# A change to a kernel

A Trainium2 kernel in raw Bass. Each change is traced through the code before it is run; then its result is given, and at the end why.

## The inputs

From the reference program:

~~~python
kernel_name = 'mk_gnn_ffn_d1_gnn_r8_321a0a'
~~~

The reference program's inputs, by name, type and shape:

~~~text
x: float32 [6250, 512]
src: int32 [106250]
dst: int32 [106250]
L0_gnn_W_self: float32 [512, 512]
L0_gnn_b_self: float32 [512]
L0_gnn_W_neigh: float32 [512, 512]
L0_gnn_gamma: float32 [512]
L0_gnn_beta: float32 [512]
L0_gnn_alpha: float32 []
L0_ffn_gate_weight: float32 [16, 512]
L0_ffn_w1: float32 [16, 256, 512]
L0_ffn_w2: float32 [16, 512, 256]
~~~

## The kernel

This version passes the check below. Parts that the changes do not touch are left out, as marked.

~~~python
import concourse.bass as bass
from concourse import mybir
from contextlib import ExitStack
P = 128
N, D, EXPERTS, FF = 6250, 512, 16, 256
EDGES = 106250
CHUNKS = D // P
TILES = -(-N // P)
TAIL = N - (TILES - 1) * P
HALF = 4
PARTS = -(-TILES // HALF)
UNROLL = 2 * HALF
ROUNDS = (TILES - 1) // UNROLL
# ... lines 14 to 28 left out
HELD = 14
SUMS = 8
LIST_TILES = 16
SELF_AT = (17, 19, 21, 23, 25)
SLOTS = -(-2 * N // P) + EXPERTS
# ... lines 34 to 39 left out
BLOCKS = -(-TILES // BLOCK)
# ... lines 41 to 44 left out
CREDIT = UNROLL
# ... lines 46 to 51 left out
POS_AT = (6, 0)
assert LATE % BODY == 0 and sum(n for _, n in BATCH) == TILES
assert STEP_REST == 1 and TILES == HALF * (PARTS - 1) + 1 and BODY == HALF
assert HELD - SUMS == RING and SLOTS <= P - 1
assert TILES == UNROLL * ROUNDS + 1 and SLOTS % RING == 0 and BODY * PARTS <= STEPS
# ... lines 57 to 63 left out
    def link(self, ins):
        ins.then_inc(self.sem, 1)
        self.n += 1
        self.eng.wait_ge(self.sem, self.start + self.n)
# ... lines 68 to 75 left out
def pieces_of(rows):
    return PIECES if rows == TAIL else ((0, rows),)
def build(nc, x, src, dst, w_self, b_self, w_neigh, gamma, beta, alpha, gate_t, w1_t, w2_t, out):
# ... lines 79 to 84 left out
    with ctx:
# ... lines 86 to 89 left out
        def sb(name, shape, dt=f32):
            return ctx.enter_context(nc.sbuf_tensor(name, shape, dt))
        table = nc.dram_tensor("table", [N, 2 * D], f16).ap()
        x1_d = nc.dram_tensor("x1_d", [TILES * P, D], f32).ap()
        x2_d = nc.dram_tensor("x2_d", [1 + N, 2 * D], f16).ap()
        w1s_d = nc.dram_tensor("w1s_d", [EXPERTS * P, 2 * CHUNKS * FF], f16).ap()
        max_d = nc.dram_tensor("max_d", [1, P], f32).ap()
        spare = nc.dram_tensor("spare", [16 * GRING, 2 * D], f16).ap()
        slots = sb("slots", [P, TILES, D])
        slots16 = slots[:, :, :].bitcast(f16)
        xt = slots16.rearrange("p t (a c n) -> p t a c n", a=2, c=CHUNKS)
        wparts = sb("wparts", [P, 2, 2, CHUNKS, D], f16)
        wsp, wnp = wparts[:, 0, :, :, :], wparts[:, 1, :, :, :]
        gwp = sb("gwp", [P, 2, CHUNKS, EXPERTS], f16)
        gammab = sb("gammab", [P, D])
        betab = sb("betab", [P, D])
# ... lines 106 to 109 left out
        identb = sb("identb", [P, P], bf16)
        ones = sb("ones", [P, P])
        before = sb("before", [P, EXPERTS + 1])
# ... lines 113 to 126 left out
        means = sb("means", [P, 2, EXPERTS])
# ... lines 128 to 133 left out
        first = sb("first", [P, TILES, EXPERTS], bf16)
        second = sb("second", [P, TILES, EXPERTS], bf16)
        top = sb("top", [P, 2, TILES])
        stats = sb("stats", [P, UNROLL, 6])
        mv = sb("mv", [P, 2 * UNROLL, 2])
        var = sb("var", [P, UNROLL])
        guess = sb("guess", [P, UNROLL])
        fix = sb("fix", [P, UNROLL])
        gs = sb("gs", [P, UNROLL])
        gb = sb("gb", [P, UNROLL])
# ... lines 144 to 147 left out
        WORK = 17920
        work = sb("work", [P, WORK])
        place = [0]
        def cut(words, start=None):
            if start is not None:
                place[0] = start
            a = place[0]
            place[0] += words
            assert place[0] <= WORK, place[0]
            return work[:, a:a + words]
        xin = cut(UNROLL * D, 0).rearrange("p (b n) -> p b n", b=UNROLL)
        xs = cut(HALF * D).rearrange("p (b n) -> p b n", b=HALF)
        tb = cut(HALF * D).bitcast(f16).rearrange("p (b n) -> p b n", b=HALF)
        BSELF_AT = 14464
        wst = cut((2 * D + EXPERTS) * CHUNKS)
        ws, wn, gw = (wst[:, a * CHUNKS:b * CHUNKS].rearrange("p (c n) -> p c n", c=CHUNKS)
                      for a, b in ((0, D), (D, 2 * D), (2 * D, 2 * D + EXPERTS)))
        assert place[0] <= BSELF_AT
        bself = cut(D, BSELF_AT)
        TABLES = GROUPS * GT + (STEPS + 3) * GT + STEPS + GROUP_CHUNKS * P + TILES
        assert place[0] <= WORK - TABLES
        idx_all = cut(GROUPS * GT, WORK - TABLES).bitcast(i32)
        negd = cut((STEPS + 3) * GT)
        steprow = cut(STEPS).bitcast(i32)
# ... lines 172 to 177 stand in the diff
            b_at[0] += words
            return scratch[:, b_at[0] - words:b_at[0]]
        srci, dsti = (cut_b(GROUP_CHUNKS * GE_EDGES).bitcast(i32).rearrange("p (c e) -> p c e", c=GROUP_CHUNKS) for _ in range(2))
        srcf, dstf = (cut_b(GROUP_CHUNKS * GE_EDGES).rearrange("p (c e) -> p c e", c=GROUP_CHUNKS) for _ in range(2))
        most = cut_b(GROUP_CHUNKS)
        bounds = cut_b(TILES - 1)
        passed = cut_b(GROUP_CHUNKS * (TILES - 1)).rearrange("p (c j) -> p c j", c=GROUP_CHUNKS)
        turnat = cut_b(1)
        kvals = cut_b(STEPS)
        later = cut_b(STEPS)
        jall = cut_b(STEPS)
        tall = cut_b(STEPS)
        clip = cut_b(STEPS)
        hit = cut_b(GROUP_CHUNKS * STEPS).rearrange("p (c k) -> p c k", c=GROUP_CHUNKS)
        upto = cut_b(GROUP_CHUNKS * STEPS).rearrange("p (c k) -> p c k", c=GROUP_CHUNKS)
        fin = cut_b(GROUP_CHUNKS)
        assert b_at[0] <= LIST_TILES * D
        gath = cut(GRING * GT * D, 0).bitcast(f16).rearrange("p (g w n) -> p g w n", g=GRING, w=GT)
        gath_row = gath.rearrange("p g w n -> p (g w n)")
        hot = cut(HOTS * GT * P // 2).bitcast(f16).rearrange("p (h w n) -> p h w n", h=HOTS, w=GT)
        away = cut(2 * GT * P // 2).bitcast(f16).rearrange("p (h w n) -> p h w n", h=2, w=GT)
        xl = cut(2 * D).rearrange("p (b n) -> p b n", b=2)
        hb = cut(D)
        stage = cut(CHUNKS * FF).rearrange("p (c n) -> p c n", c=CHUNKS)
        halved = cut(CHUNKS * FF).bitcast(f16).rearrange("p (c a n) -> p c a n", c=CHUNKS, a=2)
        wall = cut(P)
        assert place[0] <= BSELF_AT
        BT = BATCH[0][1]
        flatw = mixw[:, :, :, :].rearrange("p k t e -> p (k t e)")
        def wide_of(words):
            return words.rearrange("p (t e) -> p t e", e=EXPERTS)
        logit, cand, logit2 = (wide_of(flatw[:, n * BT * EXPERTS:(n + 1) * BT * EXPERTS]) for n in range(3))
        lead = flatw[:, 3 * BT * EXPERTS:3 * BT * EXPERTS + BT]
        mask = wide_of(flatw[:, 0:BT * EXPERTS // 2].bitcast(bf16))
        run = [wide_of(flatw[:, a * BT * EXPERTS // 2:(a + 1) * BT * EXPERTS // 2].bitcast(bf16)) for a in (4, 5)]
        prod = cand
        totals = sb("totals", [P, len(BATCH), EXPERTS], bf16)
        spread_of = slots[:, 0:TILES // 2 + 1, :].rearrange("p t n -> p (t n)").bitcast(f16)
        hots_hi, hots_lo = (spread_of[:, n * 2 * TILES * P:(n + 1) * 2 * TILES * P].rearrange("p (j n) -> p j n", j=2 * TILES)
                            for n in range(2))
        w1 = cut(CHUNKS * EXPERTS * FF, 0).bitcast(f16).rearrange("p (e c a n) -> p e c a n", e=EXPERTS, c=CHUNKS, a=2)
        hid = cut(RING * FF, CHUNKS * EXPERTS * FF).rearrange("p (b n) -> p b n", b=RING)
        old = wparts[:, :, :, :, :].rearrange("p w a c n -> p (w a c n)")
        lists_at = [0]
        def cut_o(words):
            lists_at[0] += words
            assert lists_at[0] <= RING * D
            return old[:, 2 * (lists_at[0] - words):2 * lists_at[0]].bitcast(f32)
        def per_pick(words):
            return words.rearrange("p (k t) -> p k t", k=2)
        posf, hif, lof, lof_less, kb = (per_pick(cut_o(2 * TILES)) for _ in range(5))
        posi, hii, loi = (per_pick(cut_o(2 * TILES).bitcast(i32)) for _ in range(3))
        hi16 = per_pick(cut_o(TILES).bitcast(f16))
        kslot = cut_o(EXPERTS // 2).bitcast(bf16)
        picked = wide_of(cut_o(TILES * EXPERTS // 2).bitcast(bf16))
        met, idxf = cut_o(P), cut_o(P)
        gap = cut_o(2 * P).bitcast(f16).rearrange("p (b n) -> p b n", b=4)
        x2t = old[:, RING * 2 * D:RING * 2 * D + 4 * D].rearrange("p (b a c n) -> p b a c n", b=2, a=2, c=CHUNKS)
        xft = old[:, 0:RING * 2 * D].rearrange("p (b a c n) -> p b a c n", b=RING, a=2, c=CHUNKS)
        xf = slots16[:, TILES - HELD:TILES - SUMS, :]
        sums = slots[:, TILES - SUMS:TILES, :].rearrange("p t (h f) -> p (t h) f", f=FF)
        idx2 = betab[:, 2 * SLOTS:3 * SLOTS].bitcast(i32)
        expk = betab[0:1, SLOTS:2 * SLOTS].bitcast(i32)
        es = sb("es", [P, 8])
# ... lines 242 to 266 stand in the diff
        TURN_AT, DRAFT_AT = 5, 4
        draft = ps[:, DRAFT_AT, :]
        def bank16(b, dt=f16):
            return ps[:, b, :].bitcast(dt)
        s_const, s_edge, s_pad = sem("s_const"), sem("s_edge"), sem("s_pad")
        s_wn, s_w = sem("s_wn"), sem("s_w")
        a_mv = sem("a_mv")
        a_x, a_st = sems("a_x", UNROLL), sems("a_st", HALF)
        a_stat, a_xs, a_t, a_hi, a_lo, a_mm, a_zhi, a_z = [sem(f"a_{n}") for n in ("stat", "xs", "t", "hi", "lo", "mm", "zhi", "z")]
        b_cmp, b_cnt, b_later, b_jb, b_hit, b_fin, b_idx, b_rel, b_row, b_done, b_half = [
            sem(f"b_{n}") for n in ("cmp", "cnt", "later", "jb", "hit", "fin", "idx", "rel", "row", "done", "half")]
        w_max, w_tr, w_diag, w_bc, w_scale, w_hi, w_lo = [sem(f"w_{n}") for n in
                                                          ("max", "tr", "diag", "bc", "scale", "hi", "lo")]
        v_max, v_all, v_hi, v_split, v_st, v_ld, v_w1 = [sem(f"v_{n}") for n in ("max", "all", "hi", "split", "st", "ld", "w1")]
        c_g = sems("c_g", GRING)
        c_step, c_away, c_hot, c_ev, c_mm, c_self = [sem(f"c_{n}") for n in ("step", "away", "hot", "ev", "mm", "self")]
        d_x, d_st = sems("d_res", 2), sems("d_st", 2)
        d_x1, d_x2, d_t2, d_xt = [sem(f"d_{n}") for n in ("x1", "x2", "t2", "xt")]
        d_lg, d_mask, d_pos, d_x2st, d_zero = [sem(f"d_{n}") for n in ("lg", "mask", "pos", "x2st", "zero")]
        i_row, i_lo, i_low, i_map, i_met, i_turn, i_idx = [sem(f"i_{n}") for n in ("row", "lo", "low", "map", "met", "turn", "idx")]
# ... lines 287 to 289 left out
        f_zero, f_t, f_xt, f_mm, f_pre, f_hid, f_acc = [sem(f"f_{n}") for n in ("zero", "t", "xt", "mm", "pre", "hid", "acc")]
        g_w2 = sems("g_w2", 4)
        g_sum, g_diag, g_y, g_ys, g_rep, g_yst = [sem(f"g_{n}") for n in
                                                               ("sum", "diag", "y", "ys", "rep", "yst")]
        g_ex, g_exd, g_soft, g_mixw, g_rt, g_rts, g_o, g_x, g_out = [sem(f"g_{n}") for n in
                                                                     ("ex", "exd", "soft", "mixw", "rt", "rts", "o", "x", "out")]
        f_back = sem("f_back")
        g_share, g_stack, g_row, g_col, f_late = [sem(n) for n in ("g_share", "g_stack", "g_row", "g_col", "f_late")]
        v_link, r_link, k_link, p_link, q_link = sem("v_link"), sem("r_link"), sem("k_link"), sem("p_link"), sem("q_link")
        def rounds(eng, body):
            with eng.Fori(0, ROUNDS) as it:
                body(it, UNROLL, P)
            body(ROUNDS, 1, TAIL)
        LAST = PARTS - 1
        def steps(eng, body):
            for it in range(PARTS):
                body(it, BODY, True)
            with eng.Fori(PARTS, LATE // BODY) as it:
# ... lines 308 to 311 left out
        def chunks16(a, rows):
            return a.rearrange("p (a c n) -> p a c n", a=2, c=CHUNKS)[:, :, :, 0:rows]
        block = ctx.enter_context(nc.Block())
        @block.sync
        def _(sp):
# ... lines 317 to 320 left out
            def load_x(i):
                r = rows_of(i)
                if i >= UNROLL:
                    sp.wait_ge(a_xs, i - UNROLL + 1)
                sp.dma_start(xin[0:r, i % UNROLL, :], x[i * P:i * P + r, :]).then_inc(a_x[i % UNROLL], 16)
# ... lines 326 to 346 left out
            for i in range(HALF, UNROLL):
                load_x(i)
            for i in range(TILES + 2):
                if i + UNROLL < TILES:
                    load_x(i + UNROLL)
                if i >= 2:
                    store_table(i - 2)
            def load_res(it, b, rows=P):
# ... lines 355 to 357 left out
                sp.dma_start(xl[0:rows, b % 2, :], x[ds((HALF * it + b) * P, rows), :]).then_inc(d_x[b % 2], 16)
# ... lines 359 to 362 left out
            def store_x1(it, b, rows=P):
                sp.wait_ge(d_x1, HALF * it + b + 1)
                sp.dma_start(x1_d[ds((HALF * it + b) * P, rows), :], xl[0:rows, b % 2, :]).then_inc(d_st[b % 2], 16)
# ... lines 366 to 375 left out
            def store_x2(it, b, rows=P):
# ... lines 377 to 381 left out
                sp.dma_start(x2_d[ds(j * P + 1, rows), :].unsqueeze(1), slots16[0:rows, ds(j, 1), :]).then_inc(d_x2st, 16)
# ... lines 383 to 402 left out
            with sp.Fori(0, EXPERTS // HALF) as it:
# ... lines 404 to 407 left out
            sp.dma_start(wall[:, :], max_d.to_broadcast([P, P])).then_inc(v_all, 16)
            gnn(EXPERTS // HALF)
            with sp.Fori(SPLIT_AT // HALF, (SPLIT_AT + EXPERTS) // HALF) as it:
                gnn(it, split=True)
            with sp.Fori((SPLIT_AT + EXPERTS) // HALF, LAST - 1) as it:
                gnn(it)
            gnn(LAST - 1, then_tail=True)
            def load_w1s(e):
                sp.dma_start(w1[:, e, :, :, :].rearrange("p c a n -> p (c a n)"), w1s_d[e * P:(e + 1) * P, :]).then_inc(v_w1, 16)
            sp.wait_ge(v_st, 16 * (1 + EXPERTS))
            sp.wait_ge(c_step, HOTS + STEPS)
            sp.wait_ge(c_away, STEPS)
            sp.wait_ge(c_hot, STEPS)
            for e in list(range(9)) + [12, 13, 15]:
                load_w1s(e)
            store_x1(LAST, 0, TAIL)
            store_x2(LAST, 0, TAIL)
            for b in range(2):
                sp.wait_ge(d_st[b], 16 * (1 + len(range(b, TILES, 2))))
            for e in (9, 10, 11, 14):
                load_w1s(e)
# ... lines 429 to 435 stand in the diff
                    sp.wait_ge(f_mm, through)
                    sp.nop(nofuse=True)
                else:
                    sp.wait_ge(f_mm, SLOTS + RING)
                sp.dma_start(w2[:, e, :, :], w2_t[e, :, :].rearrange("(c p) n -> p c n", p=P)).then_inc(g_w2[e // 4], 16)
            sp.wait_ge(d_lg, TILES)
# ... lines 442 to 461 stand in the diff
                    sp.wait_ge(g_x, ready(i))
                    for a, m in pieces_of(rows):
                        sp.dma_start(out[ds(i * P + a, m), :], slots[a:a + m, ds(i, 1), :]).then_inc(g_out, 16)
            rounds(sp, store_out)
            sp.wait_ge(g_out, 16 * (TILES + 1))
        @block.gpsimd
        def _(pool):
            ln = Count(pool, p_link, 0)
            loose = dict(allow_small_or_imprecise_dtypes=True)
            pool.memset(srci[:, GROUP_CHUNKS - 1, :], 0).then_inc(s_pad, 1)
            pool.memset(dsti[:, GROUP_CHUNKS - 1, :], -1).then_inc(s_pad, 1)
            pool.memset(ones[:, :], 1.0)
            ln.link(pool.memset(ones16[:, :], 1.0))
            pool.memset(mv[:, :, :], 1.0)
            pool.iota(iota_row[:, :], pattern=[[1, P]], base=0, channel_multiplier=0, **loose)
            pool.iota(iota_p[:, :], pattern=[[P, GROUP_CHUNKS]], base=0, channel_multiplier=1, **loose)
            ln.link(pool.affine_select(out=ident[:, :], in_=ones[:, :], compare_op=ALU.is_equal, fill=0.0, base=0,
                                       pattern=[[-1, P]], channel_multiplier=1))
            pool.iota(bounds[:, :], pattern=[[P, TILES - 1]], base=P, channel_multiplier=0, **loose)
# ... lines 481 to 483 left out
            pool.memset(zero[:, :], 0.0)
            pool.memset(top[:, :, :], 0.0)
            pool.memset(first[:, :, :], 0.0)
# ... lines 487 to 493 left out
            pool.tensor_copy(identb[:, :], ident[:, :])
# ... lines 495 to 522 left out
            for to, what in ((ws[:, :, :], w_self.rearrange("(c p) n -> p c n", p=P)),
                             (gw[:, :, :], gate_t.rearrange("(c p) n -> p c n", p=P)),
                             (bself[:, :], b_self.to_broadcast([P, D])), (alphab[:, :], alpha.to_broadcast([P, 1])),
                             (gammab[:, :], gamma.to_broadcast([P, D])), (betab[:, :], beta.to_broadcast([P, D]))):
                pool.dma_start(to, what).then_inc(s_w, 16)
            pool.wait_ge(s_const, 2)
            for n, s in enumerate(c_g):
                pool.dma_start(spare[16 * n:16 * (n + 1), :],
                               zero[16 * n:16 * (n + 1), :].bitcast(f16)).then_inc(s, 16 * GT)
            pool.dma_start(x2_d[0:1, :], zero[0:1, :].bitcast(f16)).then_inc(d_zero, 16)
            for q in range(1, PARTS):
                scales_of(q)
            for b in range(HALF):
                pool.wait_ge(a_st[b], 16 * (len(range(b, TILES, HALF)) + (b == 0)))
            pool.wait_ge(b_done, 1)
            for s in c_g:
                pool.wait_ge(s, 16 * GT)
            for g in range(GROUPS):
                if g >= GRING:
                    at = pool.value_load(finrow[0:1, g - GRING:g - GRING + 1], min_val=HOTS + 1, max_val=HOTS + STEPS)
                    pool.wait_ge(c_step, at)
                    pool.nop(nofuse=True)
                for w in range(GT):
                    t = GT * g + w
                    pool.indirect_dma_start(
                        out=gath[:, g % GRING, w, :], out_offset=None, in_=table[:, :],
                        in_offset=bass.IndirectOffsetOnAxis(ap=idx_all[:, t:t + 1], axis=0)).then_inc(c_g[g % GRING], 16)
            pool.wait_ge(d_zero, 16)
            pool.wait_ge(d_t2, TILES)
# ... lines 552 to 558 stand in the diff
                if k == 10:
                    lq.link(pool.memset(rep[:, :], 0.0))
                if k in (14, 18, 22, 26):
                    j = (k - 14) // 4
                    lq.link(pool.affine_select(out=rep.rearrange("p (a e) -> p a e", a=8), in_=rep.rearrange("p (a e) -> p a e", a=8),
                                               compare_op=ALU.not_equal, fill=1.0, base=j - 4 * 32 * j,
                                               pattern=[[0, 8], [-1, EXPERTS]], channel_multiplier=4))
                if k == 30:
                    lq.link(pool.memset(same[:, :, :], 1.0))
                if k == 34:
                    apart = same.rearrange("p (q j) m -> p q j m", j=4)
                    lq.link(pool.affine_select(out=apart, in_=apart, compare_op=ALU.is_equal, fill=0.0, base=0,
                                               pattern=[[1, GROUP4], [0, 4], [-1, 32]], channel_multiplier=0))
                if k == 38:
                    pool.wait_ge(g_soft, 1)
                    lq.link(pool.tensor_tensor(mixw[:, 0, :, :], first[:, :, :], wide(0), ALU.mult))
                if k == 42:
                    lq.link(pool.tensor_tensor(mixw[:, 1, :, :], second[:, :, :], wide(1), ALU.mult))
# ... lines 577 to 597 stand in the diff
                    if b in BY_PE:
                        pool.wait_ge(f_t, len(BY_PE) * it + BY_PE.index(b) + 1)
                    else:
                        pool.wait_ge(f_x[b], 16 * it)
                pool.indirect_dma_start(
                    out=xf[:, b, :], out_offset=None, in_=x2_d[:, :],
                    in_offset=bass.IndirectOffsetOnAxis(ap=idx2[:, k:k + 1], axis=0)).then_inc(f_g[b], 16)
                beside(k)
        @block.scalar
        def _(act):
            act.sem_inc(c_self, 2)
            act.dma_start(wn[:, :, :], w_neigh.rearrange("(c p) n -> p c n", p=P)).then_inc(s_wn, 16)
            def normal(i):
                r, b = rows_of(i), i % UNROLL
                act.wait_ge(a_stat, i // HALF + 1)
                if i >= HALF:
                    act.wait_ge(a_t, i - HALF + 1)
                act.activation(xs[0:r, i % HALF, :], xin[0:r, b, :], ACT.Identity, bias=gb[0:r, b:b + 1],
                               scale=gs[0:r, b:b + 1]).then_inc(a_xs, 1)
            def turned_high(i):
# ... lines 618 to 623 left out
            def neigh_high(i):
# ... lines 625 to 628 left out
                act.activation(tb[0:r, i % HALF, 0:D], ps[0:r, ZBANK + i % 2, :], ACT.Copy, scale=2.0 ** -ZBITS).then_inc(a_zhi, 1)
# ... lines 630 to 663 left out
            def take_self(i):
                rows = rows_of(i)
                act.wait_ge(c_mm, i + 1)
                act.activation(slots[0:rows, i, :], ps[0:rows, 5 + i % 2, :], ACT.Copy,
                               scale=wscale[0:rows, 5:6]).then_inc(c_self, 1)
# ... lines 669 to 704 left out
            def lows(first, last):
                gaps(first)
                gaps(first + 1)
                for n in range(first, last):
# ... lines 709 to 721 left out
            for i in range(TILES - SUMS, TILES):
                cleared = act.copy(slots[:, i, :], zero[:, :])
# ... lines 724 to 747 left out
            with act.Fori(0, SLOTS // RING - 1) as it:
                slots_of(it)
            slots_of(SLOTS // RING - 1, last=True)
            def turned_weights(q):
                n, last_rows = min(4, TILES - 4 * q), rows_of(min(4 * q + 3, TILES - 1))
                wide = (n - 1) * P + last_rows
                act.wait_ge(g_rt, q + 1)
                act.copy(stack[:, 4 * q:4 * q + n, :].rearrange("p t n -> p (t n)")[:, 0:wide],
                         ps[:, TURNED[q % 4], 0:wide]).then_inc(g_rts, 1)
            for q in range(FOURS):
                turned_weights(q)
        @block.tensor
        def _(pe):
# ... lines 761 to 773 left out
            def split_mm(to, left, right, n, start=True):
                last = None
                for c in range(n):
                    for a, w in ((0, 0), (0, 1), (1, 0)):
                        last = pe.matmul(to, left(a, c), right(w, c), start=start and c == 0 and a == 0 and w == 0,
# ... lines 779 to 839 left out
            def side(i):
                rows = rows_of(i)
                pe.wait_ge(c_self, i + 1)
                to = ps[0:rows, 5 + i % 2, :]
                split_mm(to, lambda a, c: xt[:, i, a, c, 0:rows], lambda w, c: wsp[:, w, c, :], CHUNKS).then_inc(c_mm, 1)
# ... lines 845 to 849 left out
            zero16 = zero[:, :].bitcast(f16)
            for b in range(BANKS):
                pe.matmul(ps[:, b, :], zero16[:, 0:P], zero16[:, 0:D], start=True, stop=True, skip_group_check=True)
                pe.matmul(ps[:, BANKS + b, 0:1], zero16[:, 0:P], zero16[:, 0:1], start=True, stop=True, skip_group_check=True)
            def step(it, s):
# ... lines 855 to 858 left out
                bank, at = both & (BANKS - 1), (group & (16 * (GRING - 1))) * (GT * 2 * D // 16)
# ... lines 860 to 863 left out
                for w in range(GT):
                    for half in range(2):
                        pe.matmul(ps[:, ds(bank, 1), :], hot[:, s, w, :], gath_row[:, ds(at + (2 * w + half) * D, D)].unsqueeze(1),
# ... lines 867 to 888 left out
            def place(n):
                count = BATCH[n][1]
                wide = count * EXPERTS
                to = ps[:, POS_AT[n], 0:wide]
                pe.wait_ge(d_mask, n + 1)
                pe.matmul(to, before16[:, :], mask[:, 0:count, :].rearrange("p b e -> p (b e)"), start=True, stop=False)
                if n:
                    pe.matmul(to, ones16[:, :], totals[:, n - 1, :].unsqueeze(1).to_broadcast([P, count, EXPERTS]),
                              start=False, stop=False)
                last = pe.matmul(to, ones16[:, :], run[1][:, 0:count, :].rearrange("p b e -> p (b e)"), start=False, stop=True)
                last.then_inc(d_pos, 1)
            def body(it, n, sides, late=False):
                for s in range(n):
# ... lines 902 to 909 left out
                    if late and k == STEPS - 3:
                        place(0)
# ... lines 912 to 915 left out
            place(1)
# ... lines 917 to 921 left out
            pe.matmul(ps[:, 3, 128:128 + SLOTS], ones[0:EXPERTS + 1, :], reach[:, :], start=True, stop=True).then_inc(e_list, 1)
            pe.matmul(ps[:, 4, :], zero16[:, 0:P], zero16[:, 0:D], start=True, stop=True, skip_group_check=True)
            pe.wait_ge(i_low, 2 * len(LOW_ACT[0]))
            for turn_no, n in enumerate(MAP_ORDER):
# ... lines 926 to 928 left out
                for j in range(n * MAPPED, (n + 1) * MAPPED):
                    block = j % TILES // BLOCK
                    last = pe.matmul(ps[:, 4, block * SLOTS:(block + 1) * SLOTS], hots_lo[:, j, :], hots_hi[:, j, 0:SLOTS],
# ... lines 932 to 935 left out
            def hidden(it, b):
# ... lines 937 to 943 left out
                for c in range(CHUNKS):
# ... lines 945 to 947 left out
                    last = pe.matmul(ps[:, HBANK + b, FF:2 * FF].unsqueeze(1), xft[:, b, 1, c, :], high,
# ... lines 949 to 953 left out
                pe.wait_ge(f_xt, len(BY_PE) * (it + 1) + n - 1)
                for j in range(2 * CHUNKS):
                    last = pe.transpose(bank16(6 + n % 2)[:, j * P:(j + 1) * P], xf[:, b, j * P:(j + 1) * P], identh[:, :])
                last.then_inc(f_t, 1)
            def slots_of(it, last=False):
                for b in range(RING):
                    hidden(it, b)
                    for t in AHEAD_OF[b]:
                        if t < RING:
                            turn(it, t)
                        elif not last:
                            turn(it + 1, t - RING)
            turn(0, 0)
            turn(0, 1)
            with pe.Fori(0, SLOTS // RING - 1) as it:
                slots_of(it)
            slots_of(SLOTS // RING - 1, last=True)
            def turn_weights(q):
                if q >= 4:
# ... lines 973 to 980 stand in the diff
            for q in range(4):
                turn_weights(q)
            pe.matmul(ps[:, 6, 0:EXPERTS], ones[0:EXPERTS, :], cdiag[:, :], start=True, stop=True).then_inc(g_share, 1)
            pe.wait_ge(f_acc, RING + SLOTS)
            for r in range(2):
                for j in range(4):
                    e = 8 * r + 2 * j
                    last = pe.matmul(ps[32 * j:32 * j + 32, 7, :], same[:, 4 * r, :],
                                     sums[:, e:e + 2, :].rearrange("p a f -> p (a f)"), start=r == 0, stop=r == 1)
            last.then_inc(g_sum, 1)
            for q in range(4, 6):
                turn_weights(q)
            pe.wait_ge(g_row, 1)
# ... lines 994 to 1013 stand in the diff
                for b in range(n):
                    i = UNROLL * it + b
                    pe.wait_ge(g_x, reuse(i, 4))
                    pe.matmul(ps[0:rows, MIX_BANKS[b % 4], :], stack[:, ds(i, 1), 0:rows], ystack[:, :],
                              start=True, stop=True).then_inc(g_o, 1)
            rounds(pe, mix)
        @block.vector
        def _(dve):
            dve.sem_inc(g_x, CREDIT)
            dve.sem_inc(c_ev, BANKS)
            dve.sem_inc(v_max, 1)
            dve.sem_inc(v_split, 1)
            dve.sem_inc(d_x2, 2)
            dve.sem_inc(f_acc, RING)
            dve.sem_inc(f_pre, RING)
            dve.sem_inc(f_xt, len(BY_PE))
            ln = Count(dve, v_link, 0)
            NJ = TILES - 1
            flat = lambda a: a.rearrange("p c n -> p (c n)")
            MAGIC = 0x5f3759df
            def rstd_chain(ln, scale):
                v, g, f = var[:, 0:1], guess[:, 0:1], fix[:, 0:1]
                ln.link(dve.tensor_scalar(g.bitcast(i32), v.bitcast(i32), -0.5, float(MAGIC), ALU.mult, ALU.add))
                for times_three in (3.0, 12.0):
                    ln.link(dve.tensor_scalar(f, g, g, v, ALU.mult, ALU.mult))
                    ln.link(dve.scalar_tensor_tensor(g, f, times_three, g, ALU.subtract, ALU.mult))
# ... lines 1040 to 1042 left out
            def powers(n, bank, to, turns):
# ... lines 1044 to 1054 left out
                dve.tensor_copy(wscale[:, to:to + n], ps[:, bank, 256:256 + n])
                dve.tensor_copy(wscale[:, 4 + to:4 + to + n], ps[:, bank, 256 + n:256 + 2 * n]).then_inc(w_scale, 1)
            def passed_tiles():
# ... lines 1058 to 1064 left out
                dve.tensor_tensor(passed[:, :, :], bounds[:, :].unsqueeze(1).to_broadcast([P, GROUP_CHUNKS, NJ]),
                                  most[:, :].unsqueeze(2).to_broadcast([P, GROUP_CHUNKS, NJ]), ALU.is_gt).then_inc(b_cmp, 1)
# ... lines 1067 to 1075 left out
            def hits():
                dve.wait_ge(b_jb, 1)
                ln.link(dve.tensor_copy(jall[:, :], ps[:, 6, 0:STEPS]))
                ln.link(dve.tensor_tensor(tall[:, :], kvals[:, :], jall[:, :], ALU.subtract))
# ... lines 1080 to 1089 left out
            def distances(half):
# ... lines 1091 to 1093 left out
                dve.scalar_tensor_tensor(negd[:, 0:STEPS * GT].rearrange("p (k w) -> p w k", w=GT)[:, 2 * half:2 * half + 2, :],
                                         jall[:, :].unsqueeze(1).to_broadcast([P, 2, STEPS]), float(P),
                                         ps[:, 4:6, 0:STEPS], ALU.mult, ALU.subtract).then_inc(b_fin if half else b_half, 1)
# ... lines 1097 to 1102 left out
            def stats_of(i):
                r = rows_of(i)
                dve.wait_ge(a_x[i % UNROLL], 16 * (i // UNROLL + 1))
                return dve.bn_stats(stats[0:r, i % HALF, :], xin[0:r, i % UNROLL, :])
# ... lines 1107 to 1115 left out
            def turned_low(i):
                r = rows_of(i)
                dve.wait_ge(a_hi, i + 1)
                dve.tensor_tensor(xt[:, i, 1, :, 0:r], ps[:, XBANKS[i % 3], :].rearrange("p (c n) -> p c n", c=CHUNKS)[:, :, 0:r],
                                  xt[:, i, 0, :, 0:r], ALU.subtract).then_inc(a_lo, 1)
            def neigh_low(i):
                r = rows_of(i)
                dve.wait_ge(a_zhi, i + 1)
                dve.scalar_tensor_tensor(tb[0:r, i % HALF, D:2 * D], ps[0:r, 2 + i % 2, :], 2.0 ** -ZBITS, tb[0:r, i % HALF, 0:D],
                                         ALU.mult, ALU.subtract).then_inc(a_z, 1)
# ... lines 1126 to 1129 left out
            def self_bias():
                dve.wait_ge(w_scale, 2)
                dve.tensor_scalar(alpha_less[:, :], alphab[:, :], 1.0, None, ALU.subtract)
                dve.tensor_scalar(valid[:, :], iota_p[:, 0:1], float(TAIL), None, ALU.is_lt)
                dve.tensor_scalar(nowhere[:, :], iota_p[:, 0:1], float(TAIL), float(NOWHERE), ALU.is_ge, ALU.mult)
            def self_low():
                dve.wait_ge(w_hi, CHUNKS + 1)
                dve.scalar_tensor_tensor(wsp[:, 1, :, :], ws[:, :, :], wscale[:, 1:2], wsp[:, 0, :, :], ALU.mult, ALU.subtract)
                dve.scalar_tensor_tensor(gwp[:, 1, :, :], gw[:, :, :], wscale[:, 2:3], gwp[:, 0, :, :],
                                         ALU.mult, ALU.subtract).then_inc(w_lo, 1)
# ... lines 1140 to 1152 left out
            for c in range(CHUNKS):
                dve.wait_ge(w_hi, c + 1)
                dve.scalar_tensor_tensor(wnp[:, 1, c, :], wn[:, c, :], wscale[:, 0:1], wnp[:, 0, c, :],
                                         ALU.mult, ALU.subtract).then_inc(w_lo, 1)
            turned_low(0)
            for i in range(TILES):
                if i + 1 < TILES:
                    turned_low(i + 1)
                for j in (HALF + 2 * i, HALF + 2 * i + 1) if i < HALF // 2 else ():
                    last = stats_of(j)
                    if j == UNROLL - 1:
# ... lines 1164 to 1166 left out
                for j in (UNROLL + 2 * (i - HALF // 2), UNROLL + 2 * (i - HALF // 2) + 1) if HALF // 2 <= i < HALF else \
                        (i + UNROLL,) if i >= HALF and i + UNROLL < TILES else ():
# ... lines 1169 to 1181 left out
            def gnn(it, b, rows=P, maxima=False, split=False, tail=False, closing=False):
                j, bank = HALF * it + b, (b + 1) % BANKS
                r = slice(0, rows)
# ... lines 1185 to 1190 left out
                slot, share, up1, shift1 = slots[r, ds(j, 1), :], inv[r, ds(j, 1)], rstd1[r, ds(j, 1)], nmr[r, ds(j, 1)]
                mean, unit = norm1[r, 0:1], guess[r, 0:1]
                u, u1 = draft[r, :], draft[r, :].unsqueeze(1)
# ... lines 1194 to 1198 left out
                ln.link(dve.scalar_tensor_tensor(u1, ps[r, bank, :].unsqueeze(1), share, slot, ALU.mult, ALU.add))
# ... lines 1200 to 1211 left out
                ln.link(dve.scalar_tensor_tensor(u, u, mean, gammab[r, :], ALU.subtract, ALU.mult))
# ... lines 1213 to 1220 left out
                hi, lo = slots16[r, ds(j, 1), 0:D], slots16[r, ds(j, 1), D:2 * D]
                dve.tensor_scalar(u, x1, mean, unit, ALU.subtract, ALU.mult)
                ln.link(dve.tensor_scalar(hi, x1.unsqueeze(1), mean, unit, ALU.subtract, ALU.mult))
                dve.tensor_tensor(lo, u1, hi, ALU.subtract).then_inc(d_x2, 1)
# ... lines 1225 to 1228 left out
                if split:
# ... lines 1230 to 1236 left out
                    for h in range(2):
# ... lines 1238 to 1242 left out
                        lo2 = dve.tensor_tensor(halved[:, cs, 1, :], u2, halved[:, cs, 0, :], ALU.subtract)
# ... lines 1244 to 1249 left out
                assert ln.n == LINKS, ln.n
# ... lines 1251 to 1263 left out
            with dve.Fori(0, EXPERTS // HALF) as it:
# ... lines 1265 to 1272 left out
            with dve.Fori(SPLIT_AT // HALF, (SPLIT_AT + EXPERTS) // HALF) as it:
                for b in range(HALF):
                    gnn(it, b, split=True)
            with dve.Fori((SPLIT_AT + EXPERTS) // HALF, LAST - 1) as it:
# ... lines 1277 to 1280 left out
            def route(n):
                t0, tiles = BATCH[n]
                rows = P
                r, m, at = slice(0, rows), slice(0, tiles), slice(t0, t0 + tiles)
# ... lines 1285 to 1287 left out
                wide = lambda a: a.unsqueeze(2).to_broadcast([rows, tiles, EXPERTS])
                over = lambda a: a[r, :].unsqueeze(1).to_broadcast([rows, tiles, EXPERTS])
                bank, col = LOGIT_AT(t0)
                ln.link(dve.tensor_copy(logit[r, m, :], ps[r, bank, col:col + tiles * EXPERTS].rearrange("p (b e) -> p b e", b=tiles)))
                for k, (vals, pickd) in enumerate(((logit, first), (logit2, second))):
# ... lines 1293 to 1300 left out
                    if k == 0:
                        ln.link(dve.scalar_tensor_tensor(logit2[r, m, :], first[r, at, :], -3.0e38, logit[r, m, :],
                                                         ALU.mult, ALU.add))
                masked = dve.tensor_tensor(mask[r, m, :], first[r, at, :], second[r, at, :], ALU.add)
# ... lines 1305 to 1315 left out
                assert now == 1
# ... lines 1317 to 1322 left out
            def rows_to(n):
# ... lines 1324 to 1326 left out
                for k, pickd in enumerate((first, second)):
# ... lines 1328 to 1358 left out
            dve.tensor_tensor(top[:, 1, :], top[:, 1, :], top[:, 0, :], ALU.subtract).then_inc(g_ex, 1)
# ... lines 1360 to 1364 left out
            for k, pickd in enumerate((first, second)):
                ln.link(dve.tensor_tensor(picked, pickd[:, :, :], kslot.unsqueeze(1).to_broadcast([P, TILES, EXPERTS]), ALU.mult))
                ln.link(dve.tensor_reduce(kb[:, k, :], picked, X, ALU.add))
            ln.link(dve.tensor_tensor(hi16, hif, kb, ALU.add))
            dve.tensor_scalar(reach[:, :], iota_row[0:E1, 0:SLOTS], es[0:E1, 2:3], None, ALU.is_ge).then_inc(e_reach, 1)
            flat_hi = hi16.rearrange("p k t -> p (k t)")
            for n in MAP_ORDER:
                some = slice(n * MAPPED, (n + 1) * MAPPED)
                dve.tensor_tensor(hots_hi[:, some, 0:SLOTS], iota16[:, 0:SLOTS].unsqueeze(1).to_broadcast([P, MAPPED, SLOTS]),
                                  flat_hi[:, some].unsqueeze(2).to_broadcast([P, MAPPED, SLOTS]), ALU.is_equal).then_inc(i_lo, 1)
            dve.wait_ge(i_map, 1)
            found = ps[:, 4, 0:BLOCKS * SLOTS].rearrange("p (b s) -> p b s", b=BLOCKS)
            rows = prod.rearrange("p t e -> p (t e)")[:, 0:BLOCKS * SLOTS].rearrange("p (b s) -> p b s", b=BLOCKS)
            ln.link(dve.scalar_tensor_tensor(rows, found, 0.0, block_at[:, :].unsqueeze(2).to_broadcast([P, BLOCKS, SLOTS]),
                                             ALU.is_gt, ALU.mult))
            ln.link(dve.tensor_tensor(rows, rows, found, ALU.add))
            ln.link(dve.tensor_reduce(idxf[:, 0:SLOTS], rows.rearrange("p b s -> p s b"), X, ALU.add))
            dve.tensor_copy(idx2, idxf[:, 0:SLOTS]).then_inc(i_idx, 1)
            dve.wait_ge(e_list, 1)
            dve.tensor_scalar(kend[0:1, :], ps[0:1, 3, 1:EXPERTS + 1], float(RING), None, ALU.add)
            dve.tensor_scalar(expk[0:1, :], ps[0:1, 3, 128:128 + SLOTS], float(EXPERTS), -1.0, ALU.min, ALU.add).then_inc(e_done, 1)
# ... lines 1386 to 1406 left out
            with dve.Fori(0, SLOTS // RING) as it:
                for b in range(RING):
                    halves(it, b)
                    if b:
                        gather(it, b - 1)
                gather(it, RING - 1)
            ln = Count(dve, v_link, count)
            for n, start in enumerate((32, 96, 112)):
                last = dve.tensor_scalar(less[:, n:n + 1], iota_p[:, 0:1], float(start), 1.0 if n == 1 else -1.0, ALU.is_ge, ALU.mult)
            ln.link(last)
            ln.link(dve.tensor_tensor(less[:, 0:1], less[:, 0:1], less[:, 1:2], ALU.add))
            dve.tensor_tensor(less[:, 0:1], less[:, 0:1], less[:, 2:3], ALU.add)
            dve.wait_ge(g_share, 1)
            ln.link(dve.tensor_copy(shares[:, :], ps[:, 6, 0:EXPERTS]))
            dve.wait_ge(g_sum, 1)
            dve.tensor_copy(y16[:, :], ps[:, 7, :]).then_inc(g_row, 1)
            dve.wait_ge(g_col, 1)
            turned_sums = ps[:, 6, :].rearrange("p (m c j r) -> p m c j r", m=2, c=2, j=4)
            by_row = lambda a: a.rearrange("p (r j m) -> p r j m", r=2, j=4)
            for c in range(FF // P):
                last = dve.tensor_tensor(by_row(means[:, c, :]), turned_sums[:, :, c, :, 0:2].rearrange("p m j r -> p r j m"),
# ... lines 1428 to 1435 stand in the diff
            yr, third = ps[:, 5, :], slice(64, 96)
            ln.link(dve.tensor_copy(yhigh, yr))
            ln.link(dve.scalar_tensor_tensor(ystack[:, :], yhigh, less[:, 0:1], yr, ALU.mult, ALU.add))
# ... lines 1439 to 1455 stand in the diff
           L0_ffn_gate_weight, L0_ffn_w1, L0_ffn_w2):
    import numpy as np
    import concourse.bacc as bacc
    from concourse.bass_utils import run_bass_kernel_spmd
    arrays = {
        "x": x, "src": src, "dst": dst,
        "w_self": L0_gnn_W_self, "b_self": np.asarray(L0_gnn_b_self).reshape(1, D), "w_neigh": L0_gnn_W_neigh,
        "gamma": np.asarray(L0_gnn_gamma).reshape(1, D), "beta": np.asarray(L0_gnn_beta).reshape(1, D),
        "alpha": np.asarray(L0_gnn_alpha).reshape(1, 1),
        "gate_t": np.asarray(L0_ffn_gate_weight).T,
        "w1_t": np.asarray(L0_ffn_w1).reshape(EXPERTS, FF, CHUNKS, P).transpose(0, 3, 2, 1).reshape(EXPERTS * P, CHUNKS * FF),
        "w2_t": np.asarray(L0_ffn_w2).transpose(0, 2, 1),
    }
    arrays = {f"in_{n}": np.ascontiguousarray(a) for n, a in arrays.items()}
    nc = bacc.Bacc("TRN2", target_bir_lowering=False, num_devices=1)
    args = [nc.dram_tensor(n, a.shape, mybir.dt.from_np(a.dtype), kind="ExternalInput").ap() for n, a in arrays.items()]
    args.append(nc.dram_tensor("out_x", (N, D), mybir.dt.float32, kind="ExternalOutput").ap())
    build(nc, *args)
    r = run_bass_kernel_spmd(nc, [arrays], core_ids=[0])
    return r.results[0]["out_x"]
~~~

## The check

Each version is built for the chip and then run in the instruction-level simulator with its race detector on. The run must end, and the outputs must be finite and agree with the reference within bounds. A version can fail by a data race, a semaphore race, a deadlock, NaN or inf, wrong values, a read of memory that it has not written, or a refusal by the build. The simulator fills memory that was never written with NaN and refuses most reads of bytes that still belong to an earlier tile.

## Change 1, to the kernel above

~~~diff
--- before.py
+++ after.py
@@ -172,6 +172,7 @@
         finrow = cut(GROUP_CHUNKS * P).bitcast(i32)
         turnrow = cut(TILES).bitcast(i32)
         mixw = sb("mixw", [P, 2, TILES, EXPERTS])
+        zero = sb("zero", [P, D])
         scratch = slots[:, TILES - LIST_TILES:TILES, :].rearrange("p t n -> p (t n)")
         b_at = [0]
         def cut_b(words):
@@ -242,25 +243,23 @@
         block_at = sb("block_at", [P, BLOCKS])
         steps49 = sb("steps49", [EXPERTS, TILES])
         reach = sb("reach", [EXPERTS + 1, SLOTS])
-        erow = gammab[:, 0:4 * SLOTS].rearrange("p (a k) -> p a k", a=4)
         w2 = cut(EXPERTS * 2 * D, 0).rearrange("p (e c n) -> p e c n", e=EXPERTS, c=2)
         yhigh = cut(D // 2).bitcast(bf16)
         ystack, ylow = cut(D // 2).bitcast(bf16), cut(D)
+        assert place[0] <= WORK - D
         STACKED = TILES * 8 * EXPERTS
         MIX_BANKS = (3, 4, 6, 7)
         GROUP4 = EXPERTS // 4
         stack = old[:, 0:STACKED].bitcast(bf16).rearrange("p (t n) -> p t n", t=TILES)
         FOURS = -(-TILES // 4)
-        RAW = 28
-        raw = slots[:, RAW:TILES - HELD, :].rearrange("p t n -> p (t n)")[:, 0:STACKED // 2].bitcast(bf16).rearrange(
-            "p (t n) -> p t n", t=TILES)
+        LOADED = TILES - HELD
+        pair = mixw[:, 1, :, :].rearrange("p t e -> p (t e)").bitcast(bf16).rearrange("p (t w e) -> p t w e", t=TILES, w=2)
         after = old[:, STACKED:STACKED + 2 * 640].bitcast(f32)
         same = after[:, 0:EXPERTS * 32].rearrange("p (e m) -> p e m", e=EXPERTS)
         rep = after[:, EXPERTS * 32:EXPERTS * 32 + P]
-        diag = flatw[:, 0:2 * EXPERTS * 32].rearrange("p (c e m) -> p c e m", c=2, e=EXPERTS)
+        diag = [a[:, :].rearrange("p (e m) -> p e m", e=EXPERTS) for a in (gammab, zero)]
         TURNED = (1, 2, 3, 4)
-        zero = sb("zero", [P, D])
-        y16 = flatw[:, 2 * EXPERTS * 32:2 * EXPERTS * 32 + D]
+        y16 = work[:, WORK - D:WORK]
         ps = ctx.enter_context(nc.psum_tensor("ps", [P, 8, 512], f32))
         HBANK = 0
         XBANKS, ZBANK = (0, 1, 7), 2
@@ -429,7 +428,7 @@
             def load_x1(i, rows):
                 for a, n in pieces_of(rows):
                     sp.dma_start(slots[a:a + n, ds(i, 1), :], x1_d[ds(i * P + a, n), :].unsqueeze(1)).then_inc(
-                        f_back if i < RAW else f_late, 16)
+                        f_back if i < LOADED else f_late, 16)
             def load_w2(e):
                 if e < EXPERTS - 1:
                     through = sp.value_load(kend[0:1, e:e + 1], min_val=RING, max_val=RING + SLOTS)
@@ -442,20 +441,17 @@
             sp.wait_ge(i_map, 1)
             for it in range(EXPERTS + 1):
                 sp.wait_ge(f_mm, RING * it + RING)
-                for i in (2 * it, 2 * it + 1) if 2 * it < RAW else ():
+                for i in (2 * it, 2 * it + 1):
                     load_x1(i, P)
                 if it == 1:
                     sp.wait_ge(e_done, 1)
                 if it:
                     load_w2(it - 1)
-            for i in range(TILES - HELD, TILES - SUMS):
+            for i in range(2 * (EXPERTS + 1), TILES - SUMS):
                 load_x1(i, P)
             sp.wait_ge(g_sum, 1)
             for i in range(TILES - SUMS, TILES):
                 load_x1(i, rows_of(i))
-            sp.wait_ge(g_rt, FOURS)
-            for i in range(RAW, TILES - HELD):
-                load_x1(i, P)
             def store_out(it, n, rows):
                 for b in range(n):
                     i = UNROLL * it + b
@@ -552,7 +548,6 @@
             pool.wait_ge(d_x2st, 16 * (1 + TILES))
             pool.wait_ge(i_idx, 1)
             lq = Count(pool, q_link, 0)
-            part = lambda k: raw[:, :, k * EXPERTS:(k + 1) * EXPERTS]
             w = mixw[:, 0, :, :]
             wide = lambda k: top[:, k, :].unsqueeze(2).to_broadcast([P, TILES, EXPERTS])
             def beside(k):
@@ -577,21 +572,15 @@
                 if k == 46:
                     lq.link(pool.tensor_tensor(w, w, mixw[:, 1, :, :], ALU.add))
                 if k == 50:
-                    lq.link(pool.tensor_copy(part(0), w))
-                if k in (54, 58):
-                    pool.tensor_copy(part(2 + (k - 54) // 2), part(0))
+                    lq.link(pool.tensor_copy(pair[:, :, 0, :], w))
+                if k == 54:
+                    lq.link(pool.tensor_tensor(w, w, pair[:, :, 0, :], ALU.subtract))
+                if k == 58:
+                    lq.link(pool.tensor_copy(pair[:, :, 1, :], w))
                 if k == 62:
-                    lq.link(pool.tensor_tensor(w, w, part(0), ALU.subtract))
+                    lq.link(pool.tensor_tensor(w, w, pair[:, :, 1, :], ALU.subtract))
                 if k == 66:
-                    lq.link(pool.tensor_copy(part(1), w))
-                if k in (70, 74):
-                    pool.tensor_copy(part(3 + (k - 70) // 2), part(1))
-                if k == 78:
-                    lq.link(pool.tensor_tensor(w, w, part(1), ALU.subtract))
-                if k == 82:
-                    lq.link(pool.tensor_copy(part(6), w))
-                if k == 86:
-                    pool.tensor_copy(part(7), part(6)).then_inc(g_stack, 1)
+                    pool.tensor_copy(first[:, :, :], w).then_inc(g_stack, 1)
             for k in range(SLOTS):
                 it, b = divmod(k, RING)
                 if it:
@@ -973,8 +962,11 @@
                     pe.wait_ge(g_rts, q - 3)
                 for i in range(4 * q, min(4 * q + 4, TILES)):
                     rows = rows_of(i)
-                    last = pe.matmul(ps[:, TURNED[q % 4], i % 4 * P:i % 4 * P + rows], raw[0:rows, i, :], identb[0:rows, 0:rows],
-                                     start=True, stop=True)
+                    to = ps[:, TURNED[q % 4], i % 4 * P:i % 4 * P + rows]
+                    pe.matmul(to[0:96, :], pair[0:rows, i, :, :].unsqueeze(1).to_broadcast([rows, 3, 2, EXPERTS]),
+                              identb[0:rows, 0:rows], start=True, stop=True)
+                    last = pe.matmul(to[96:128, :], first[0:rows, i, :].unsqueeze(1).to_broadcast([rows, 2, EXPERTS]),
+                                     identb[0:rows, 0:rows], start=True, stop=True)
                 last.then_inc(g_rt, 1)
             pe.wait_ge(g_stack, 1)
             pe.wait_ge(f_pre, RING + SLOTS - 1)
@@ -994,20 +986,22 @@
             for n in range(4):
                 last = pe.transpose(ps[:, 6, n * P:(n + 1) * P], y16[:, n * P:(n + 1) * P], ident[:, :])
             last.then_inc(g_col, 1)
-            pe.wait_ge(g_diag, 1)
-            for q in range(GROUP4):
-                pe.wait_ge(g_w2[q], 16 * 4)
-                for c in range(FF // P):
+            for q in range(6, 8):
+                turn_weights(q)
+            for c in range(FF // P):
+                pe.wait_ge(g_diag, c + 1)
+                for q in range(GROUP4):
+                    if c == 0:
+                        pe.wait_ge(g_w2[q], 16 * 4)
                     for j in range(4):
-                        last = pe.matmul(ps[32 * j:32 * j + 32, 0, :], diag[:, c, 4 * q + j, :], w2[:, 4 * q + j, c, :],
+                        last = pe.matmul(ps[32 * j:32 * j + 32, 0, :], diag[c][:, 4 * q + j, :], w2[:, 4 * q + j, c, :],
                                          start=q == 0 and c == 0, stop=q == GROUP4 - 1 and c == FF // P - 1)
-                if q < GROUP4 - 1:
-                    turn_weights(6 + 2 * q)
-                    turn_weights(7 + 2 * q)
             last.then_inc(g_y, 1)
-            turn_weights(FOURS - 1)
+            turn_weights(8)
             pe.wait_ge(g_ys, 1)
             pe.matmul(ps[:, 5, :], rep[:, :], y16[:, :], start=True, stop=True).then_inc(g_rep, 1)
+            for q in range(9, FOURS):
+                turn_weights(q)
             pe.wait_ge(g_rts, FOURS)
             pe.wait_ge(g_yst, 1)
             def mix(it, n, rows):
@@ -1428,8 +1422,7 @@
                                          by_row(shares[:, :]), ALU.mult)
             ln.link(last)
             for c in range(FF // P):
-                last = dve.tensor_tensor(diag[:, c, :, :], same, means[:, c, :].unsqueeze(2).to_broadcast([P, EXPERTS, 32]), ALU.mult)
-            last.then_inc(g_diag, 1)
+                dve.tensor_tensor(diag[c], same, means[:, c, :].unsqueeze(2).to_broadcast([P, EXPERTS, 32]), ALU.mult).then_inc(g_diag, 1)
             dve.wait_ge(g_y, 1)
             dve.tensor_copy(y16[:, :], ps[:, 0, :]).then_inc(g_ys, 1)
             dve.wait_ge(g_rep, 1)
@@ -1439,17 +1432,17 @@
             ln.link(dve.tensor_tensor(ylow[third, :], yr[third, :], yhigh[third, :], ALU.subtract))
             dve.tensor_tensor(ystack[third, :], ylow[third, :], ystack[third, :], ALU.subtract).then_inc(g_yst, 1)
             count += ln.n
-            dve.wait_ge(f_back, 16 * RAW)
+            dve.wait_ge(f_back, 16 * LOADED)
             def mix(it, n, rows):
                 for b in range(n):
                     i = UNROLL * it + b
                     slot = slots[0:rows, ds(i, 1), :]
                     dve.wait_ge(g_o, ready(i))
                     dve.tensor_tensor(slot, slot, ps[0:rows, MIX_BANKS[b % 4], :].unsqueeze(1), ALU.add).then_inc(g_x, 1)
-            with dve.Fori(0, RAW // UNROLL) as it:
+            with dve.Fori(0, LOADED // UNROLL) as it:
                 mix(it, UNROLL, P)
-            dve.wait_ge(f_late, 16 * (TILES - RAW + 1))
-            with dve.Fori(RAW // UNROLL, ROUNDS) as it:
+            dve.wait_ge(f_late, 16 * (HELD + 1))
+            with dve.Fori(LOADED // UNROLL, ROUNDS) as it:
                 mix(it, UNROLL, P)
             mix(ROUNDS, 1, TAIL)
 def kernel(x, src, dst, L0_gnn_W_self, L0_gnn_b_self, L0_gnn_W_neigh, L0_gnn_gamma, L0_gnn_beta, L0_gnn_alpha,
~~~

### Trace

1. The hunks, in order.
- `zero` is allocated earlier, at the same size.
- `erow` (a view of `gammab`) is dropped. An assert `place[0] <= WORK - D` is added. `RAW = 28` and `raw` (slots 28..34) become `LOADED` and `pair` (the `mixw[:, 1]` half, as bf16). `diag` moves from `flatw` to `gammab` and `zero`, and `y16` moves to the end of `work`.
- `load_x1` splits `f_back`/`f_late` at `LOADED`. The load loops are reordered and the wait on `g_rt` for slots 28..34 is gone.
- Pool: the `part` copies become `pair` copies and a final copy into `first`; `g_stack` is signalled at k == 66.
- PE `turn_weights`: two matmuls per tile, into partitions 0..95 and 96..127.
- PE tail: the c/q loops are swapped, `g_diag` is waited for per c, and the turns move.
- DVE: `g_diag` increments once per c. The mix loops and waits use `LOADED` and `HELD`.

2. Constants. TILES = 49, TAIL = 6250 - 6144 = 106, and SLOTS = 98 + 16 = 114. RING = HELD - SUMS = 6, LOADED = 35, ROUNDS = 6, FOURS = 13.

3. Do the load counts agree? The loop over `it` = 0..16 loads 2·it and 2·it+1, which are tiles 0 to 33: trip 0 gives 0 and 1, trip 8 gives 16 and 17, trip 16 gives 32 and 33. `range(2 * (EXPERTS + 1), TILES - SUMS)` is 34..40, and the last loop is 41..48. Each tile is loaded once. `f_back` receives tiles 0..34, so 35·16 = `16 * LOADED`. `f_late` receives 35..48, which is 14 tiles. The tail is split by `pieces_of`; the old target, TILES - RAW + 1 = 22 for 21 tiles, shows two pieces. That makes 15·16 = `16 * (HELD + 1)`. Both waits ask for the full total, so partial DMA increments cannot satisfy them.

4. Are slots 28..34 free when the loads write them? Their later reader was `raw`, now gone. `hots_hi`/`hots_lo` need 2·98·128 = 25088 f16 words, inside slots 0..24, and `sp.wait_ge(i_map, 1)` precedes all loads. `xf` is slots 35..40 and `sums` is 41..48. Tile 28 loads at it = 14, after `f_mm` >= 90, which follows pool's wait on `d_x2st` for every store out of the slots. `x1_d` was fully stored before, by the `d_st` waits. Closed.

5. Slots 35..40 are loaded after trip 16, whose `load_w2(15)` executes `sp.wait_ge(f_mm, SLOTS + RING)`. All hidden matmuls are then complete, so every transpose out of `xf` is too. Tiles 41..48 still follow `sp.wait_ge(g_sum, 1)`. Closed.

6. Does the second DVE loop touch late slots too soon? The first Fori runs 0..3, tiles 0..31, after `f_back`. The second runs 4..5, tiles 32..47, after `f_late`; the tail is 48. Tiles 32..34 are covered by `f_back`, which was waited on before. Closed.

7. Space of `y16`. After `w2` the place is 16384, then 16640, 16896 and 17408 with `ylow`. WORK - D = 17408, so the assert holds exactly and `y16` is words 17408..17919. `hid` starts at 16384 with 256 per ring entry, so `y16` covers `hid` entries 4 and 5. The first write, `dve.tensor_copy(y16[:, :], ps[:, 7, :])`, waits on `g_sum`, and PE issues that only after `pe.wait_ge(f_acc, RING + SLOTS)`, when every slot has been accumulated. The routing tables at that end belong to the edge stage and `hid` already replaced them. The second write to `y16` follows `g_y`, which follows PE's transposes of it; those ended with `g_col`, which DVE waited for. The read by `rep` follows `g_ys`. Closed.

8. Does `diag` in `gammab` or `zero` destroy a live value? Both are 512 words = 16·32, so the views fit. `gammab` is read by DVE's `gnn`, long before, in an instruction that is linked. `idx2` and `expk` live in `betab`, not `gammab`. `zero` is read by PE's clearing matmuls, earlier in PE order than `g_col`; by the DMAs that pool waits for through `c_g` and `d_zero`; and by ACT's `act.copy(slots[:, i, :], zero[:, :])`, which clears the `sums` area before anything accumulates there. DVE writes `diag[1]` after `g_col`, which follows `f_acc`. Any reader in left-out lines, and any use of `erow` there, cannot be checked.

9. Pool chain. k 38 and 42 fill the two halves and 46 adds them into `w`, linked. k 50 then overwrites `mixw[:, 1]` through `pair[:, :, 0, :]`: 784 f32 words are 1568 bf16 = 49·2·16, so it fits, and the link after k 46 orders the read before it. 54, 58 and 62 make residual, second part, residual, each linked. 66 copies into `first`. Pool's own read at k 38 is linked, and DVE's reads in `picked` precede `i_idx`, which pool waited for. DVE's `rows`, which lies in `prod`, was read before `idx2` was written. Nothing printed writes `mixw` or `first` afterwards. Every step is in k < 114.

10. Is the layout the same? The old parts: k 54 and 58 wrote parts 2 and 4, k 70 and 74 parts 3 and 5, low parts were 6 and 7. That is h m h m h m l l. The broadcast of `pair` by 3 gives h m h m h m in rows 0..95, and the broadcast of `first` by 2 gives l l in rows 96..127. Identical.

11. Legality and PSUM of the two matmuls. Stationary [rows, 3, 2, 16] has 96 columns and output 96 partitions from 0; the second has 32 columns from 96, a valid column tile start in the Trainium skill's TensorE page. The zero step is along the free dims, three of them, within a 4-D pattern. Partitions stay in dim 0. Operands are all bf16. Does the second `start=True` clear the first? The skill's PSUM page limits clearing to the bank × quadrants written: 0..2 and 3 are disjoint, and neither group accumulates further. A later tile's start clears bits, not data. The two writes are different column tiles, not different row tiles, so the bank is shared legally. The tail uses rows 106 on both operands. `g_rt` rides on the last matmul, and matmuls complete in order. Closed, short of an unseen builder rule about broadcast weights.

12. PE order for deadlock. Turns 0..3, 4..5, 6..7, 8 and 9..12 are still ascending. q waits `g_rts` >= q - 3, and ACT's `turned_weights` waits only for `g_rt`. Turn 6 needs copy 2, and turn 12 copy 8. `g_diag` c = 0 needs `g_col`, sent earlier. `g_ys` needs `g_y`, sent earlier. `g_w2` comes from SP, whose loads wait on `f_mm` and not on this tail. There is no cycle.

13. Banks. Turns use 1..4, y uses 0, `rep` 5, transposes 6, sums 7. DVE's reads of 6 finish before `g_diag`, and mix starts after `g_rts` >= 13 and `g_yst`. No engines meet on one bank.

14. The y accumulation: c = 0, q = 0 starts each of the four quadrants, c = 1, q = 3 stops it, and the eight terms per quadrant are the same set. The `g_w2[q]` waits at c == 0 cover c = 1. `g_diag` is incremented twice by one engine, so >= 1 means `diag[0]` and >= 2 both. `means` is linked before.

15. Forecast. No fault follows from the printed lines. The riskiest new access is `diag[1]` written over `zero`, closed by the `g_col` wait after `f_acc`; next is `y16` over `hid`, closed by `g_sum`. The residual risk is unseen uses of `zero`, `erow` or `first`, and the broadcast stationary operand. The expected result is a pass.

Verdict before the run: it passes the check (chance of passing: 86 in 100).

### Result

The version was refused by the build.

~~~text
AssertionError: matmul: the stationary operand (lhsT) lowers to [[3136, 128], [0, 3], [1, 32]], which must be a [K, M] pattern with exactly one free dimension (got 3 dims including the partition dim); slice or rearrange lhsT so its free dims merge (the compiler back end: "RHS AP can only have one free dimension")
  line 1466, in kernel: build(nc, *args)
  line 748, in build: @block.tensor
  line 974, in _: turn_weights(q)
  line 966, in turn_weights: pe.matmul(to[0:96, :], pair[0:rows, i, :, :].unsqueeze(1).to_broadcast([rows, 3, 2, EXPERTS]),
~~~

## Trying a fix

The build refuses the first `pe.matmul` of `turn_weights`: its stationary operand lowers to `[[3136, 128], [0, 3], [1, 32]]`. There 3136 is the bf16 row of `mixw`, 128 the `rows`, and `[1, 32]` the merged `w` and `e`. The zero step of the broadcast by 3 cannot merge with it, so two free dimensions remain where one is allowed. Step 11 judged such operands by the 4-D pattern and left only this rule open. The next line slips likewise: `first` broadcast by 2 gives `[0, 2], [1, 16]`. A repair has to supply 32 contiguous columns per quadrant. `pair` has them, so three matmuls can repeat it. The low part must be stored twice, since partition 112 starts no column tile. Once `first` holds it, `mixw[:, 0]` is dead and has exactly that room.

~~~diff
--- before.py
+++ after.py
@@ -254,5 +254,6 @@
         FOURS = -(-TILES // 4)
         LOADED = TILES - HELD
-        pair = mixw[:, 1, :, :].rearrange("p t e -> p (t e)").bitcast(bf16).rearrange("p (t w e) -> p t w e", t=TILES, w=2)
+        twin, pair = (mixw[:, n, :, :].rearrange("p t e -> p (t e)").bitcast(bf16).rearrange("p (t w e) -> p t w e", t=TILES, w=2)
+                      for n in range(2))
         after = old[:, STACKED:STACKED + 2 * 640].bitcast(f32)
         same = after[:, 0:EXPERTS * 32].rearrange("p (e m) -> p e m", e=EXPERTS)
@@ -581,5 +582,9 @@
                     lq.link(pool.tensor_tensor(w, w, pair[:, :, 1, :], ALU.subtract))
                 if k == 66:
-                    pool.tensor_copy(first[:, :, :], w).then_inc(g_stack, 1)
+                    lq.link(pool.tensor_copy(first[:, :, :], w))
+                if k == 70:
+                    lq.link(pool.tensor_copy(twin[:, :, 0, :], first[:, :, :]))
+                if k == 74:
+                    pool.tensor_copy(twin[:, :, 1, :], first[:, :, :]).then_inc(g_stack, 1)
             for k in range(SLOTS):
                 it, b = divmod(k, RING)
@@ -964,7 +969,8 @@
                     rows = rows_of(i)
                     to = ps[:, TURNED[q % 4], i % 4 * P:i % 4 * P + rows]
-                    pe.matmul(to[0:96, :], pair[0:rows, i, :, :].unsqueeze(1).to_broadcast([rows, 3, 2, EXPERTS]),
-                              identb[0:rows, 0:rows], start=True, stop=True)
-                    last = pe.matmul(to[96:128, :], first[0:rows, i, :].unsqueeze(1).to_broadcast([rows, 2, EXPERTS]),
+                    for j in range(3):
+                        pe.matmul(to[32 * j:32 * j + 32, :], pair[0:rows, i, :, :].rearrange("p w e -> p (w e)"),
+                                  identb[0:rows, 0:rows], start=True, stop=True)
+                    last = pe.matmul(to[96:128, :], twin[0:rows, i, :, :].rearrange("p w e -> p (w e)"),
                                      identb[0:rows, 0:rows], start=True, stop=True)
                 last.then_inc(g_rt, 1)
~~~

Each stationary operand is now 32 contiguous bf16 columns, and each output one quadrant, so the h m h m h m l l order stays. `twin` needs 49·2·16 = 1568 bf16, exactly the 784 words of `mixw[:, 0]`; the links at 66 and 70 order its overwriting after the last read of `w`. `g_stack` comes at 74, before 114. The main risk left is a fault later in the build or an unprinted use of `zero`, `gammab` or `mixw`. Chance of passing: 83 in 100.

The patched version passed the check.

The pass confirms that plain 32-column stationary operands build and that the outputs with the doubled low part stay within the check's bounds; it tests no hunk alone, and the patched version was not run on a chip. The patch cures the fault. It gives up part of the saving: two Pool copies come back, and `g_stack` comes at k == 74 instead of 66, against 86 before the change. Each tile takes four matmuls, where change 1 wrote two and the kernel before it one. The link at 66 alone orders the overwriting after the last read of `w`; the link at 70 orders two copies to different bytes. The message asks for one free dimension, not for contiguous columns as the try says; 32 contiguous columns are one way to meet it.

## Why change 1 failed

The rule is known here from the build's message, which quotes the compiler back end: a stationary operand may keep only one free dimension after merging. Before the change, Pool stored all eight parts side by side in `raw`, so `raw[0:rows, i, :]` was one contiguous run of 128 columns and the repeats were data, not a step in the pattern.

On a chip. The build refuses this version, so no program exists and nothing reaches a chip.

The trace in hindsight. Step 11 went wrong. It took the zero step as legal: "The zero step is along the free dims, three of them, within a 4-D pattern." That applies the general operand pattern to the stationary operand, whose rule is narrower. The step then ended with "Closed, short of an unseen builder rule about broadcast weights".

The printed code pointed to it. The broadcast in `place`, `totals[:, n - 1, :].unsqueeze(1).to_broadcast(...)`, is a moving operand, so it was no precedent. The old kernel spent Pool copies on parts 2 to 5 and part 7, which should have raised the question of why the repeats were stored.

Step 15 named the broadcast stationary operand as a residual risk, but only after unseen uses of buffers, and the pass that it expected was wrong. Steps 9 and 10 hold: the space and the part order, which the patched version relies on, are right.

To carry over. Whenever a matmul's stationary operand has several free dimensions, from a broadcast or otherwise, and `perf_mode` is not DoubleRow, reduce the pattern by hand: after merging, exactly one free dimension must remain. A zero-step repeat of several elements does not merge with a run of step 1.
